# A change to a kernel

A Trainium2 kernel in raw Bass. Each change is traced through the code before it is run; then its result is given, and at the end why.

## The inputs

From the reference program:

~~~python
kernel_name = 'mk_gnn_preln_d1_gnn_r64_70a215'
_drawn_inputs = setup_inputs
def setup_inputs(seed: int=0):
    np.random.seed(seed)
    _w = jnp.asarray
    def _rec_inputs():
        import jax
        import jax.numpy as jnp
        _gk = jax.random.key(seed)
        x = -0.000202 + 1 * jax.random.normal(jax.random.fold_in(_gk, 1), (100000, 64), jnp.float32)
        _s = jax.random.randint(jax.random.fold_in(_gk, 2), (25000,), 0, 100000, jnp.int32)
        _d = jax.random.randint(jax.random.fold_in(_gk, 3), (25000,), 0, 100000, jnp.int32)
        _loop = jnp.arange(100000, dtype=jnp.int32)
        src = jnp.concatenate([_s, _d, _loop])
        dst = jnp.concatenate([_d, _s, _loop])
        _o = jnp.argsort(dst, stable=True)
        src = src[_o]
        dst = dst[_o]
        return (x, src, dst)
    x, src, dst = _rec_inputs()
    def _L0_gnn_setup():
        import jax, jax.numpy as jnp
        import numpy as np
        N = 100000
        D = 64
        H = 128
        E = 25000
        key = jax.random.key(seed)
        k_nodes, k_edges, k_w1, k_w2 = jax.random.split(key, 4)
        nodes = jax.random.normal(k_nodes, (N, D), dtype=jnp.float32)
        edges = jax.random.randint(k_edges, (E, 2), 0, N, dtype=jnp.int32)
        W1 = jax.random.normal(k_w1, (2 * D, H), dtype=jnp.float32) * (1.0 / np.sqrt(2 * D))
        b1 = jnp.zeros((H,), dtype=jnp.float32)
        W2 = jax.random.normal(k_w2, (H, D), dtype=jnp.float32) * (1.0 / np.sqrt(H))
        b2 = jnp.zeros((D,), dtype=jnp.float32)
        return {'nodes': nodes, 'edges': edges, 'W1': W1, 'b1': b1, 'W2': W2, 'b2': b2}
    _L0_gnn_all = _L0_gnn_setup()
    _L0_gnn_in = {k: v for k, v in _L0_gnn_all.items() if k in ('W1', 'b1', 'W2', 'b2')}
    del _L0_gnn_all
    return {'x': x, 'src': src, 'dst': dst, 'L0_gnn_W1': _L0_gnn_in['W1'], 'L0_gnn_b1': _L0_gnn_in['b1'], 'L0_gnn_W2': _L0_gnn_in['W2'], 'L0_gnn_b2': _L0_gnn_in['b2']}
def setup_inputs(seed=0):
    import zlib
    import numpy as np
    out = dict(_drawn_inputs(seed))
    spreads = {'L0_gnn_b1': (0.0, 0.1), 'L0_gnn_b2': (0.0, 0.1)}
    factors = {}
    for name, (base, spread) in spreads.items():
        noise = np.random.default_rng([zlib.crc32(name.encode()), seed]).standard_normal(out[name].shape)
        drawn = base * np.exp(spread * noise) if base else spread * noise
        out[name] = jnp.asarray(drawn.astype(out[name].dtype))
    for name, factor in factors.items():
        out[name] = (out[name] * factor).astype(out[name].dtype)
    return out
~~~

## The kernel

This version passes the check below. Parts that the changes do not touch are left out, as marked.

~~~python
from contextlib import ExitStack
import concourse.bass as bass
from concourse import mybir
F32 = mybir.dt.float32
BF16 = mybir.dt.bfloat16
I32 = mybir.dt.int32
ALU = mybir.AluOpType
ACT = mybir.ActivationFunctionType
AX = mybir.AxisListType
P = 128
BANK = 512
ENDS = 2
TILES = 2
SLOTS = TILES * ENDS
PER_ROUND = 2
PARTS = 3
EPS = 1e-5
FAR = 1 << 23
def gnn_layer(
    nc: bass.Bass,
    x: bass.AP,
    src: bass.AP,
# ... lines 23 to 28 left out
):
    N, D = x.shape
    E = src.shape[0]
    H = W1.shape[1]
    assert H == P and 2 * D == P
    ROUND = PER_ROUND * TILES
    COLS = -(-E // P)
    COLS += -COLS % ROUND
    LAST = E - (P - 1) * COLS
    assert 1 < LAST <= COLS
    BITS = COLS.bit_length()
    assert N << BITS < 1 << 31
    BLOCKS = -(-(COLS + 4 * TILES) * ENDS // P)
    WIDE = BLOCKS * P // ENDS
    R = 8
    CHUNK = P * R
    NCH = -(-N // CHUNK)
    NCH += NCH % 2
    OVER = NCH * CHUNK - N
    assert 0 <= OVER <= CHUNK
    LEAST = NCH + 2
    MOST = COLS // ROUND
    assert LEAST < MOST
    SPREAD = 2 * ROUND
    TAIL = LEAST * ROUND - SPREAD
    TAIL_W = WIDE - TAIL
    TAIL_BLOCK = TAIL * ENDS // P
    assert (TAIL + SPREAD) * ENDS <= (TAIL_BLOCK + 1) * P and P * TAIL_W < 1 << 24
    FILL = 25
    NF = N // (P * FILL)
    REST = N - NF * P * FILL
    REST_P = 32
    REST_R = REST // REST_P
    assert REST_P * REST_R == REST and REST_R <= FILL
    FC = 2
    FB = 3
    STEPS = (NCH - FC) // FC
    assert STEPS % FB == 0 and NCH % FC == 0
    acc = nc.dram_tensor("accumulator", [N + ENDS * P, D], F32).ap()
    dense = nc.dram_tensor("dense", [NCH * CHUNK, D], F32).ap()
    tile_rows = nc.dram_tensor("tile_rows", [WIDE * ENDS, P], F32).ap()
    tail_rows = nc.dram_tensor("tail_rows", [P * TAIL_W, ENDS], F32).ap()
    with ExitStack() as ctx:
        def sb(name, shape, dt=F32):
            return ctx.enter_context(nc.sbuf_tensor(name, shape, dt))
        def sem(name):
            return ctx.enter_context(nc.semaphore(name))
        ident = sb("ident", [P, P])
        ones = sb("ones", [P, P])
        before = sb("before", [P, P], BF16)
# ... lines 79 to 82 left out
        w1 = sb("w1", [P, H])
        w1x = sb("w1x", [P, H])
        w1s = sb("w1s", [P, H])
        w2 = sb("w2", [P, D])
        b1c = sb("b1c", [P, 1])
        b2r = sb("b2r", [P, D])
        b2s = sb("b2s", [1, SLOTS, D])
        s_raw = sb("s_raw", [P, COLS], I32)
        d_raw = sb("d_raw", [P, COLS], I32)
        d_next = sb("d_next", [P, COLS], I32)
        loop_e = sb("loop_e", [P, COLS])
        drop = sb("drop", [P, COLS])
        keep = sb("keep", [P, COLS])
# ... lines 96 to 122 left out
        s_idx = [sb(f"s_idx{u}", [P, SLOTS], I32) for u in range(2)]
        rows = [sb(f"rows{u}", [P, SLOTS, D]) for u in range(2)]
        upd = [sb(f"upd{u}", [P, SLOTS, D]) for u in range(2)]
        ends = [sb(f"ends{u}", [P, SLOTS, P]) for u in range(2)]
        same = [sb(f"same{u}", [P, SLOTS, P], BF16) for u in range(2)]
        seen = [sb(f"seen{u}", [P, TILES, 3, P], BF16) for u in range(2)]
        dup = sb("dup", [P, SLOTS])
        away = sb("away", [P, SLOTS])
        e_sum = sb("e_sum", [P, SLOTS])
        e_cen = sb("e_cen", [P, SLOTS, D])
        e_sq = sb("e_sq", [P, SLOTS, D])
        e_var = sb("e_var", [P, SLOTS])
        e_std = sb("e_std", [P, SLOTS])
        e_inv = sb("e_inv", [P, SLOTS])
        e_h = sb("e_h", [P, SLOTS, D])
# ... lines 138 to 155 left out
        bank = [ctx.enter_context(nc.psum_tensor(f"bank{b}", [P, BANK], F32)) for b in range(8)]
        E_TURN, E_HID, E_MSG, E_UPD, N_TURN, N_HID, N_MSG = bank[0], bank[1], bank[2], bank[3], bank[4], bank[5:7], bank[7]
# ... lines 158 to 164 left out
        list_turned = sem("list_turned")
        list_copied = sem("list_copied")
        list_stored = sem("list_stored")
        tail_summed = sem("tail_summed")
        tail_steps = sem("tail_steps")
        tail_idx_set = sem("tail_idx_set")
        tail_stored = sem("tail_stored")
        tail_in = sem("tail_in")
        tail_turned = sem("tail_turned")
        tail_copied = sem("tail_copied")
        filled = sem("filled")
        rounds_set = sem("rounds_set")
        root_table = sem("root_table")
        g_idx_set = sem("g_idx_set")
        gathered = [sem(f"gathered{u}") for u in range(2)]
        added = [sem(f"added_{n}") for n in ("src", "dst")]
        pool_steps = sem("pool_steps")
        scattered = sem("scattered")
        all_scattered = sem("all_scattered")
        ends_in = [sem(f"ends_in{u}") for u in range(2)]
        same_set = sem("same_set")
        seen_set = sem("seen_set")
        dup_set = sem("dup_set")
        away_set = sem("away_set")
        s_idx_set = sem("s_idx_set")
        e_summed = sem("e_summed")
        e_centred = sem("e_centred")
        e_squared = sem("e_squared")
        e_var_set = sem("e_var_set")
        e_std_set = sem("e_std_set")
        e_inv_set = sem("e_inv_set")
# ... lines 196 to 223 left out
        f_in = [sem(f"f_in{b}") for b in range(FB)]
        f_stored = [sem(f"f_stored{b}") for b in range(FB)]
        f_out_set = sem("f_out_set")
        COUNTED = 7
        FILL_MADE = COUNTED + 5
        KEPT = FILL_MADE + 6
        FITS = 2
        LISTED = KEPT + 3 + 4 * BITS + 7
        SETUP_DONE = LISTED + 4 + 2
        N_FILLS = NF + 1
        ALL_WEIGHTS = 16 * 6
        ALL_CONSTS = 9
        GROUPS = [list(range(b, min(b + 4, BLOCKS))) for b in range(0, BLOCKS, 4)]
        assert len(GROUPS) <= 6
        block = ctx.enter_context(nc.Block())
        def flat(a):
            return a.rearrange("p s d -> p (s d)")
        def each(a):
            return a.unsqueeze(2).to_broadcast([a.shape[0], a.shape[1], D])
        def columns(k, first):
            return flat(edges[:, bass.ds(k * ROUND + first, TILES), :])
        def by_tile(a):
            return a[:].rearrange("p (t e) q -> p t e q", e=ENDS)
        def by_tile_column(k, first):
            return edges[:, bass.ds(k * ROUND + first, TILES), :]
        def by_end(a, end):
            return a[:].rearrange("p (t e) -> p t e", e=ENDS)[:, :, end]
        def messages():
            return E_MSG[:, 0:SLOTS * D].rearrange("p (s d) -> p s d", s=SLOTS)
        def more_rounds(engine):
            engine.wait_ge(rounds_set, 1)
            return engine.value_load(rounds_i[0:1, 0:1], min_val=0, max_val=MOST - LEAST)
        @block.sync
        def _(sp):
            sp.wait_ge(padded, 3)
            for raw, first in ((s_raw, src), (d_raw, dst)):
                for lo, hi in ((0, 112), (112, P - 1)):
                    sp.dma_start(raw[lo:hi, :], first[lo * COLS:hi * COLS].rearrange("(p n) -> p n", n=COLS)
                                 ).then_inc(lists_in, 16)
                sp.dma_start(raw[P - 1:P, 0:LAST], first[(P - 1) * COLS:E][None, :]).then_inc(lists_in, 16)
            for lo, hi in ((0, 112), (112, P - 1)):
                sp.dma_start(d_next[lo:hi, :], dst[lo * COLS + 1:hi * COLS + 1].rearrange("(p n) -> p n", n=COLS)
                             ).then_inc(lists_in, 16)
            sp.dma_start(d_next[P - 1:P, 0:LAST - 1], dst[(P - 1) * COLS + 1:E][None, :]).then_inc(lists_in, 16)
            sp.wait_ge(setup, FILL_MADE)
            for c in range(NF):
                sp.dma_start(acc[c * P * FILL:(c + 1) * P * FILL, :].rearrange("(p r) d -> p r d", p=P),
                             b2_fill[:]).then_inc(filled, 16)
            sp.dma_start(acc[NF * P * FILL:N, :].rearrange("(p r) d -> p r d", p=REST_P),
                         b2_fill[0:REST_P, 0:REST_R]).then_inc(filled, 16)
            sp.wait_ge(setup, LISTED)
            sp.dma_start(tail_rows.rearrange("(p n) e -> p n e", p=P), edges[:, TAIL:, :]).then_inc(tail_stored, 16)
            def load_ends(u, first_row):
                sp.dma_start(flat(ends[u][:]),
                             tile_rows[bass.ds(first_row, SLOTS), :].rearrange("s q -> (s q)").partition_broadcast(P)
                             ).then_inc(ends_in[u], 16)
            def load_x(first):
                sp.dma_start(nx[:], x[bass.ds(first, CHUNK), :].rearrange("(p r) d -> p r d", p=P)).then_inc(n_in, 16)
            def sp_round(k, load, old):
                for u in range(2):
                    sp.wait_ge(same_set, k * 2 + (u + 1))
# ... lines 285 to 309 left out
            sp.wait_ge(all_scattered, 1)
            def load_step(b, first):
                for to, whence, at in ((fs, acc, first), (fn, dense, first + OVER)):
                    sp.dma_start(to[b][:], whence[bass.ds(at, FC * CHUNK), :].rearrange("(c p r) d -> p c r d", p=P, c=FC)
                                 ).then_inc(f_in[b], 16)
# ... lines 315 to 321 left out
            with sp.Fori(1, STEPS // FB) as k:
                for b in range(FB):
                    sp.wait_ge(f_stored[b], k * 16 + (16 if b == 0 else 0))
                    load_step(b, k * (FC * FB * CHUNK) + (FC * b * CHUNK - OVER))
            sp.wait_ge(f_stored[0], 16 * (STEPS // FB + 1))
            load_step(0, FC * STEPS * CHUNK - OVER)
        @block.gpsimd
        def _(pool):
            nc.gpsimd.memset(zeros[:], 0.0).then_inc(zeroed, 1)
            nc.gpsimd.memset(ones[:], 1.0).then_inc(consts, 1)
            nc.gpsimd.memset(eps[:], EPS).then_inc(consts, 1)
            pool.wait_ge(consts, 1)
            nc.gpsimd.affine_select(out=ident[:], in_=ones[:], compare_op=ALU.is_equal, fill=0.0, base=0,
                                    pattern=[[-1, P]], channel_multiplier=1).then_inc(consts, 1)
            nc.gpsimd.affine_select(out=before[:], in_=ones[:], compare_op=ALU.is_gt, fill=0.0, base=0,
                                    pattern=[[-1, P]], channel_multiplier=1).then_inc(consts, 1)
            nc.gpsimd.iota(column[:], [[1, COLS]], base=0, channel_multiplier=0,
                           allow_small_or_imprecise_dtypes=True).then_inc(consts, 1)
            nc.gpsimd.iota(spare[:], [[0, TILES], [P, ENDS]], base=N, channel_multiplier=1,
                           allow_small_or_imprecise_dtypes=True).then_inc(consts, 1)
            nc.gpsimd.iota(rank[:], [[P, SPREAD]], base=0, channel_multiplier=1,
                           allow_small_or_imprecise_dtypes=True).then_inc(consts, 1)
            nc.gpsimd.iota(stay[:], [[1, SPREAD]], base=0, channel_multiplier=TAIL_W,
                           allow_small_or_imprecise_dtypes=True).then_inc(consts, 1)
            nc.gpsimd.iota(none[:], [[0, 1]], base=TAIL_W - 1, channel_multiplier=TAIL_W,
                           allow_small_or_imprecise_dtypes=True).then_inc(consts, 1)
            pool.wait_ge(zeroed, 1)
            for end in range(ENDS):
                pool.dma_start(acc[N + end * P:N + (end + 1) * P, :], zeros[:, end, :]).then_inc(added[end], 16)
            pool.sem_inc(scattered, 1)
            def gather(u, s):
                pool.indirect_dma_start(
                    out=rows[u][:, s, :], out_offset=None, in_=x[:, :],
                    in_offset=bass.IndirectOffsetOnAxis(ap=g_idx[u][:, s:s + 1], axis=0)).then_inc(gathered[u], 16)
            def scatter_tile(u, t, k):
                if t == 0:
                    pool.wait_ge(e_upd_set, k * 2 + (u + 1))
                    pool.wait_ge(s_idx_set, k * 2 + (u + 1))
                    pool.sem_inc(pool_steps, 1)
                done = k * (16 * ROUND) + 16 * (u * TILES + t + 1)
                for end in range(ENDS):
                    pool.wait_ge(added[end], done)
                pool.sem_inc(pool_steps, 1)
                for end in range(ENDS):
                    s = ENDS * t + end
                    pool.indirect_dma_start(
                        out=acc[:, :], out_offset=bass.IndirectOffsetOnAxis(ap=s_idx[u][:, s:s + 1], axis=0),
                        in_=upd[u][:, s, :], in_offset=None, compute_op=ALU.add).then_inc(added[end], 16)
                if t == 0:
                    pool.sem_inc(scattered, 1)
            more = more_rounds(pool)
            for i in range(3):
                pool.wait_ge(g_idx_set, i + 1)
                if i == 2:
                    pool.wait_ge(e_centred, 1)
                for s in range(SLOTS):
                    gather(i % 2, s)
                if i == 1:
                    pool.wait_ge(tail_idx_set, 1)
                    pool.wait_ge(tail_stored, 16)
                    pool.wait_ge(list_turned, len(GROUPS))
                    pool.sem_inc(pool_steps, 1)
                    for c in range(SPREAD):
                        pool.indirect_dma_start(
                            out=edges[:, TAIL + c, :], out_offset=None, in_=tail_rows[:, :],
                            in_offset=bass.IndirectOffsetOnAxis(ap=row_i[:, c:c + 1], axis=0)).then_inc(tail_in, 16)
            pool.wait_ge(filled, 16 * N_FILLS)
            with pool.Fori(0, more + (LEAST - 1)) as k:
                for u in range(2):
                    pool.wait_ge(g_idx_set, k * 2 + (u + 4))
                    pool.wait_ge(e_centred, k * 2 + (u + 2))
                    pool.sem_inc(pool_steps, 1)
                    for t in range(TILES):
                        for end in range(ENDS):
                            gather(1 - u, ENDS * t + end)
                        scatter_tile(u, t, k)
            for u in range(2):
                for t in range(TILES):
                    scatter_tile(u, t, more + (LEAST - 1))
            for i in range(ENDS):
                pool.wait_ge(added[i], more * (16 * ROUND) + 16 * (LEAST * ROUND + 1))
            pool.sem_inc(all_scattered, 1)
        @block.scalar
        def _(act):
            act.dma_start(w1[:], W1).then_inc(weights_in, 16)
            act.dma_start(w1x[0:D, :], W1[D:2 * D, :]).then_inc(weights_in, 16)
            act.dma_start(w1x[D:2 * D, :], W1[0:D, :]).then_inc(weights_in, 16)
            act.dma_start(w2[:], W2).then_inc(weights_in, 16)
            act.dma_start(b1c[:], b1[:, None]).then_inc(weights_in, 16)
            act.dma_start(b2r[:], b2.partition_broadcast(P)).then_inc(weights_in, 16)
            act.wait_ge(consts, ALL_CONSTS)
            nc.scalar.activation(root_of[:], eps[:], ACT.Sqrt).then_inc(root_table, 1)
# ... lines 414 to 422 left out
            def square_pair(m):
                act.wait_ge(e_centred, m)
                nc.scalar.activation(e_sq[:], e_cen[:], ACT.Square).then_inc(e_squared, 1)
            def root_pair(m):
                act.wait_ge(e_var_set, m)
                nc.scalar.activation(e_std[:], e_var[:], ACT.Sqrt, bias=eps[:], scale=1.0 / D).then_inc(e_std_set, 1)
            def turn_pair(m):
                act.wait_ge(e_turned, m)
                nc.scalar.copy(e_hT[:], E_TURN[:, 0:TILES * P]).then_inc(e_hT_set, 1)
            def part_pair(which, whole, ready, n):
                act.wait_ge(ready, n)
                nc.scalar.copy(e_part[:, which], whole).then_inc(e_part_set, 1)
            def sum_pair(v, m):
                act.wait_ge(scattered, m)
                act.wait_ge(e_upd_made, m)
                nc.scalar.copy(flat(upd[v][:]), E_UPD[:, 0:SLOTS * D]).then_inc(e_upd_set, 1)
            def act_slot(u, k, new, first=False):
                n, m = k * 2 + (u + 1), k * 2 + (u + 2)
                if not first:
                    sum_pair(1 - u, k * 2 + u)
                square_pair(m)
                root_pair(m)
                act.wait_ge(e_hid_made, n)
                nc.scalar.activation(e_hid[:].rearrange("p e t n -> p (e t n)"), E_HID[:], ACT.Relu,
                                     bias=b1c[:]).then_inc(e_hid_set, 1)
                if new and u == 1:
                    act.wait_ge(n_turned, k + 1)
                    nc.scalar.copy(n_hT[:], N_TURN[:]).then_inc(n_hT_set, 1)
                turn_pair(m)
                if new and u == 0:
                    act.wait_ge(n_centred, k + 1)
                    nc.scalar.activation(n_sq[:], n_cen[:], ACT.Square).then_inc(n_squared, 1)
                part_pair(0, messages(), e_msg_made, n)
                if new and u == 0:
                    act.wait_ge(n_var_set, k + 1)
                    nc.scalar.activation(n_std[:], n_var[:], ACT.Sqrt, bias=eps[:], scale=1.0 / D
                                         ).then_inc(n_std_set, 1)
                for half in range(2):
                    if new and u == 1:
                        act.wait_ge(n_hid_made, k * 2 + (half + 1))
                        nc.scalar.activation(n_hid[:, half], N_HID[half][:], ACT.Relu, bias=b1c[:]
                                             ).then_inc(n_hid_set, 1)
                    if half == 0:
                        part_pair(1, e_rest[:], e_rest_set, n)
# ... lines 467 to 473 left out
            act.wait_ge(list_stored, 16 * len(GROUPS))
            nc.scalar.copy(turned_list[:, TAIL_BLOCK, :], E_TURN[:, TILES * P:(TILES + 1) * P]).then_inc(tail_copied, 1)
            act.wait_ge(tail_copied, 1)
            act.dma_start(tile_rows[TAIL_BLOCK * P:(TAIL_BLOCK + 1) * P, :], turned_list[:, TAIL_BLOCK, :]
# ... lines 478 to 484 left out
            sum_pair(1, more * PER_ROUND + LEAST * PER_ROUND)
            def store_step(b, first, count):
                act.wait_ge(f_out_set, count)
                act.dma_start(out[bass.ds(first, FC * CHUNK), :].rearrange("(c p r) d -> p c r d", p=P, c=FC),
                              fs[b][:]).then_inc(f_stored[b], 16)
# ... lines 490 to 500 left out
            for b in range(FB):
                act.wait_ge(f_stored[b], 16 * (STEPS // FB + (2 if b == 0 else 0)))
        @block.vector
        def _(dve):
            count = [0]
            def step(ins):
                count[0] += 1
                ins.then_inc(setup, 1)
                dve.wait_ge(setup, count[0])
# ... lines 510 to 560 left out
            tail_count = [0]
            def tail_step(ins):
                tail_count[0] += 1
                ins.then_inc(tail_steps, 1)
                dve.wait_ge(tail_steps, tail_count[0])
            dve.wait_ge(tail_summed, 1)
# ... lines 567 to 571 left out
                                         ALU.add, ALU.max))
            step(nc.vector.tensor_scalar(rounds_f[:, 0:1], fits[0:1, :], -1.0, 1.0, ALU.mult, ALU.add))
            step(nc.vector.tensor_tensor(rounds_i[:, 1:2], rounds_f[:, 1:2], rounds_f[:, 0:1], ALU.mult))
            nc.vector.tensor_scalar(rounds_i[:, 0:1], rounds_i[:, 1:2], ROUND.bit_length() - 1, None,
                                    ALU.arith_shift_right).then_inc(rounds_set, 1)
            step(nc.vector.tensor_tensor(w1s[:], w1[:], w1x[:], ALU.add))
            step(nc.vector.tensor_copy(b2s[:], b2r[0:1, :].unsqueeze(1).to_broadcast([1, SLOTS, D])))
            assert count[0] == SETUP_DONE
            def prepare(u, cols):
                nc.vector.tensor_scalar(g_idx[u][:], cols, float(N - 1), None, ALU.min).then_inc(g_idx_set, 1)
            def centre_pair(u, m, between=None):
                nc.vector.tensor_reduce(e_sum[:], rows[u][:], AX.X, ALU.add).then_inc(e_summed, 1)
                if between:
                    between()
                dve.wait_ge(e_summed, m)
                nc.vector.scalar_tensor_tensor(out=e_cen[:], in0=each(e_sum[:]), scalar=-1.0 / D, in1=rows[u][:],
                                               op0=ALU.mult, op1=ALU.add).then_inc(e_centred, 1)
            def var_pair(m):
                dve.wait_ge(e_squared, m)
                nc.vector.tensor_reduce(e_var[:], e_sq[:], AX.X, ALU.add).then_inc(e_var_set, 1)
            def node_pair(m):
                dve.wait_ge(e_std_set, m)
                nc.vector.reciprocal(e_inv[:], e_std[:]).then_inc(e_inv_set, 1)
                dve.wait_ge(e_inv_set, m)
                nc.vector.scalar_tensor_tensor(out=e_h[:], in0=e_cen[:], scalar=0.0, in1=each(e_inv[:]),
                                               op0=ALU.max, op1=ALU.mult).then_inc(e_h_set, 1)
            def dve_slot(u, k, new, old):
                n, m = k * 2 + (u + 1), k * 2 + (u + 2)
                dve.wait_ge(ends_in[u], k * 16 + 16)
                nc.vector.tensor_tensor(seen[u][:, :, 2], by_tile(ends[u])[:, :, 0],
                                        by_tile_column(k, u * TILES)[:, :, 1].unsqueeze(2).to_broadcast([P, TILES, P]),
                                        ALU.is_equal).then_inc(seen_set, 1)
                nc.vector.tensor_tensor(same[u][:], ends[u][:],
# ... lines 605 to 607 left out
                def ahead():
                    dve.wait_ge(same_set, n)
                    nc.vector.tensor_tensor(seen[u][:, :, 0:2], by_tile(same[u]),
                                            before[:].unsqueeze(1).unsqueeze(1).to_broadcast([P, TILES, ENDS, P]),
                                            ALU.mult).then_inc(seen_set, 1)
                centre_pair(1 - u, m, between=ahead)
                dve.wait_ge(seen_set, k * 4 + (2 * u + 2))
                nc.vector.tensor_reduce(by_end(dup, 1), seen[u][:, :, 1:3].rearrange("p t c q -> p t (c q)"), AX.X,
                                        ALU.add).then_inc(dup_set, 1)
                var_pair(m)
                nc.vector.tensor_reduce(by_end(dup, 0), seen[u][:, :, 0], AX.X, ALU.add).then_inc(dup_set, 1)
                dve.wait_ge(e_turned, n)
                node_pair(m)
                if new and u == 0:
                    dve.wait_ge(n_in, k * 16 + 16)
                    nc.vector.tensor_reduce(n_sum[:], nx[:], AX.X, ALU.add).then_inc(n_summed, 1)
                dve.wait_ge(dup_set, k * 4 + (2 * u + 2))
                nc.vector.scalar_tensor_tensor(out=away[:], in0=dup[:], scalar=0.0, in1=spare[:],
                                               op0=ALU.is_gt, op1=ALU.mult).then_inc(away_set, 1)
                if new and u == 0:
                    dve.wait_ge(n_summed, k + 1)
                    nc.vector.scalar_tensor_tensor(out=n_cen[:], in0=each(n_sum[:]), scalar=-1.0 / D, in1=nx[:],
                                                   op0=ALU.mult, op1=ALU.add).then_inc(n_centred, 1)
                if old and u == 1:
                    dve.wait_ge(n_msg_made, k)
                    dve.wait_ge(n_out_free, k)
                    nc.vector.scalar_tensor_tensor(out=n_out[:], in0=N_MSG[:].rearrange("p (r d) -> p r d", r=R),
                                                   scalar=flags[:, 2:3], in1=n_xh[:], op0=ALU.mult,
                                                   op1=ALU.add).then_inc(n_out_set, 1)
                prepare(1 - u, columns(k, (u + 3) * TILES))
                if new and u == 0:
                    dve.wait_ge(n_squared, k + 1)
                    nc.vector.tensor_reduce(n_var[:], n_sq[:], AX.X, ALU.add).then_inc(n_var_set, 1)
                dve.wait_ge(e_msg_made, n)
                dve.wait_ge(e_part_set, k * 4 + (2 * u + 1))
                nc.vector.tensor_tensor(e_rest[:], messages(), e_part[:, 0], ALU.subtract).then_inc(e_rest_set, 1)
                if new and u == 0:
                    dve.wait_ge(n_std_set, k + 1)
                    nc.vector.reciprocal(n_inv[:], n_std[:]).then_inc(n_inv_set, 1)
                    dve.wait_ge(n_inv_set, k + 1)
                    nc.vector.scalar_tensor_tensor(out=n_h[:], in0=n_cen[:], scalar=0.0, in1=each(n_inv[:]),
                                                   op0=ALU.max, op1=ALU.mult).then_inc(n_h_set, 1)
                if new and u == 1:
                    dve.wait_ge(n_h_set, k + 1)
                    if old:
                        dve.wait_ge(n_out_set, k)
                    nc.vector.tensor_tensor(n_xh[:], nx[:], n_h[:], ALU.add).then_inc(n_xh_set, 1)
                dve.wait_ge(e_rest_set, n)
                dve.wait_ge(e_part_set, k * 4 + (2 * u + 2))
                nc.vector.tensor_tensor(e_part[:, 2], e_rest[:], e_part[:, 1], ALU.subtract).then_inc(e_split_set, 1)
                dve.wait_ge(away_set, n)
                dve.wait_ge(scattered, n)
                nc.vector.tensor_tensor(s_idx[u][:], columns(k, u * TILES), away[:], ALU.max).then_inc(s_idx_set, 1)
            def deal_tail():
                tail_step(nc.vector.tensor_tensor(ended[:], tail_end[:].unsqueeze(1).to_broadcast([P, SPREAD, P]),
                                                  rank[:].unsqueeze(2).to_broadcast([P, SPREAD, P]), ALU.is_le))
                tail_step(nc.vector.tensor_reduce(whose[:], ended[:], AX.X, ALU.add))
                tail_step(nc.vector.tensor_tensor(ended_at[:], tail_end[:].unsqueeze(1).to_broadcast([P, SPREAD, P]),
                                                  ended[:], ALU.mult))
                tail_step(nc.vector.tensor_reduce(its_first[:], ended_at[:], AX.X, ALU.max))
                tail_step(nc.vector.scalar_tensor_tensor(out=row[:], in0=whose[:], scalar=float(TAIL_W), in1=rank[:],
                                                         op0=ALU.mult, op1=ALU.add))
                tail_step(nc.vector.tensor_tensor(row[:], row[:], its_first[:], ALU.subtract))
                tail_step(nc.vector.tensor_scalar(row_is[:], rank[:], tail_end[:, P - 1:P], None, ALU.is_lt))
                tail_step(nc.vector.scalar_tensor_tensor(out=row[:], in0=row[:], scalar=none[:], in1=row_is[:],
                                                         op0=ALU.subtract, op1=ALU.mult))
                tail_step(nc.vector.tensor_scalar(row[:], row[:], none[:], None, ALU.add))
                tail_step(nc.vector.tensor_tensor(row[:], row[:], stay[:], ALU.subtract))
                tail_step(nc.vector.scalar_tensor_tensor(out=row[:], in0=row[:], scalar=fits[:], in1=stay[:],
                                                         op0=ALU.mult, op1=ALU.add))
                nc.vector.tensor_copy(row_i[:], row[:]).then_inc(tail_idx_set, 1)
            more = more_rounds(dve)
            for i in range(3):
                if i == 2:
                    deal_tail()
                    dve.wait_ge(gathered[0], 16 * SLOTS)
                    centre_pair(0, 1)
                prepare(i % 2, flat(edges[:, i * TILES:(i + 1) * TILES, :]))
            var_pair(1)
            node_pair(1)
            for u in range(2):
                dve_slot(u, 0, True, False)
            dve.wait_ge(tail_in, 16 * SPREAD)
            with dve.Fori(1, NCH) as k:
                for u in range(2):
                    dve_slot(u, k, True, True)
            for u in range(2):
                dve_slot(u, NCH, False, True)
            with dve.Fori(NCH + 1, more + LEAST) as k:
                for u in range(2):
                    dve_slot(u, k, False, False)
            def sum_step(b, landed):
                dve.wait_ge(f_in[b], landed)
                nc.vector.tensor_tensor(fs[b][:], fs[b][:], fn[b][:], ALU.add).then_inc(f_out_set, 1)
            for t in range(FB):
                sum_step(t, 64 if t == 0 else 32)
            with dve.Fori(1, STEPS // FB) as k:
                for b in range(FB):
# ... lines 706 to 708 left out
        def _(pe):
            pe.wait_ge(consts, ALL_CONSTS)
            pe.wait_ge(setup, COUNTED)
            nc.tensor.matmul(bank[7][:, 0:2], ones[:], counts[:], start=True, stop=True).then_inc(sums, 1)
            pe.wait_ge(setup, KEPT)
            nc.tensor.transpose(bank[6][0:1, 0:P], kept[:], ident[:]).then_inc(sums, 1)
            nc.tensor.matmul(bank[5][:, 0:P], tail_n[:], upto[:], start=True, stop=True).then_inc(tail_summed, 1)
            pe.wait_ge(setup, LISTED)
            for n, group in enumerate(GROUPS):
                for b in group:
                    last = nc.tensor.transpose(bank[n][:, (b % 4) * P:(b % 4 + 1) * P],
                                               flat(edges[:, b * P // ENDS:(b + 1) * P // ENDS, :]), ident[:])
                last.then_inc(list_turned, 1)
            pe.wait_ge(weights_in, ALL_WEIGHTS)
            pe.wait_ge(setup, SETUP_DONE)
            pe.wait_ge(list_copied, len(GROUPS))
            def turn_pair(m):
                pe.wait_ge(e_h_set, m)
                for t in range(TILES):
                    last = nc.tensor.transpose(E_TURN[:, t * P:(t + 1) * P],
                                               flat(e_h[:, ENDS * t:ENDS * (t + 1), :]), ident[:])
                last.then_inc(e_turned, 1)
            def turn_chunk(k):
                pe.wait_ge(n_h_set, k + 1)
                for r in range(R // 2):
                    last = nc.tensor.transpose(N_TURN[:, r * P:(r + 1) * P], flat(n_h[:, 2 * r:2 * r + 2, :]), ident[:])
                last.then_inc(n_turned, 1)
            def hidden_chunk(k):
                pe.wait_ge(n_hT_set, k + 1)
                for half in range(2):
                    part = slice(half * D, half * D + D)
                    nc.tensor.matmul(N_HID[half][:], w1s[part, :], n_hT[part, :], start=True, stop=True
                                     ).then_inc(n_hid_made, 1)
            def message_chunk(k, half):
                pe.wait_ge(n_hid_set, k * 2 + (half - 1))
                for r in range(R // 2):
                    o = (2 * r + half) * D
                    last = nc.tensor.matmul(N_MSG[:, o:o + D], n_hid[:, half, r * P:(r + 1) * P], w2[:],
                                            start=True, stop=True)
                if half == 1:
                    last.then_inc(n_msg_made, 1)
            def sum_pair(v, n):
                pe.wait_ge(e_split_set, n)
                pe.wait_ge(same_set, n)
                pe.wait_ge(seen_set, n * 2)
                for t in range(TILES):
                    src_s, dst_s = ENDS * t, ENDS * t + 1
                    for s, terms in ((src_s, ((same[v][:, src_s, :], src_s), (seen[v][:, t, 2, :], dst_s))),
                                     (dst_s, ((same[v][:, dst_s, :], dst_s),))):
                        for i, (shares, whose) in enumerate(terms):
                            for part in range(PARTS):
                                last = nc.tensor.matmul(E_UPD[:, s * D:(s + 1) * D], shares, e_part[:, part, whose, :],
                                                        start=(i == 0 and part == 0),
                                                        stop=(i == len(terms) - 1 and part == PARTS - 1))
                last.then_inc(e_upd_made, 1)
            def pe_slot(u, k, new, old, first=False):
                n, m = k * 2 + (u + 1), k * 2 + (u + 2)
                if not first:
                    sum_pair(1 - u, k * 2 + u)
                pe.wait_ge(e_hT_set, n)
                for end, w in enumerate((w1, w1x)):
                    last = nc.tensor.matmul(E_HID[:, end * TILES * P:(end + 1) * TILES * P], w[:], e_hT[:],
                                            start=True, stop=True)
                last.then_inc(e_hid_made, 1)
                if old and u == 0:
                    message_chunk(k, 0)
                if new and u == 1:
                    turn_chunk(k)
                turn_pair(m)
                nc.tensor.matmul(E_MSG[:, 0:SLOTS * D], ones[0:1, :], b2s[:].rearrange("p s d -> p (s d)"),
                                 start=True, stop=False)
                pe.wait_ge(e_hid_set, n)
                for t in range(TILES):
                    for end in range(ENDS):
                        s = ENDS * t + end
                        last = nc.tensor.matmul(E_MSG[:, s * D:(s + 1) * D], e_hid[:, end, t, :], w2[:],
                                                start=False, stop=(s == SLOTS - 1))
                last.then_inc(e_msg_made, 1)
                if old and u == 0:
                    message_chunk(k, 1)
                if new and u == 1:
                    hidden_chunk(k)
            more = more_rounds(pe)
            turn_pair(1)
            for u in range(2):
                pe_slot(u, 0, True, False, first=(u == 0))
            pe.wait_ge(tail_in, 16 * SPREAD)
            pe.wait_ge(e_hT_set, PER_ROUND + 1)
            nc.tensor.transpose(E_TURN[:, TILES * P:(TILES + 1) * P],
                                flat(edges[:, TAIL_BLOCK * P // ENDS:(TAIL_BLOCK + 1) * P // ENDS, :]), ident[:]
                                ).then_inc(tail_turned, 1)
            pe.wait_ge(tail_copied, 1)
            with pe.Fori(1, NCH) as k:
                for u in range(2):
# ... lines 803 to 809 left out
_INS = ["x", "src", "dst", "L0_gnn_W1", "L0_gnn_b1", "L0_gnn_W2", "L0_gnn_b2"]
def kernel(**inputs):
# ... lines 812 to 817 left out
    for name in _INS:
        a = _np.ascontiguousarray(inputs[name])
        arrays[f"in_{name}_dram"] = a
        args.append(nc.dram_tensor(f"in_{name}_dram", a.shape, _mybir.dt.from_np(a.dtype), kind="ExternalInput").ap())
    out = nc.dram_tensor("out_dram", arrays["in_x_dram"].shape, _mybir.dt.float32, kind="ExternalOutput").ap()
# ... lines 823 to 826 left out
~~~

## The check

Each version is built for the chip and then run in the instruction-level simulator with its race detector on. The run must end, and the outputs must be finite and agree with the reference within bounds. A version can fail by a data race, a semaphore race, a deadlock, NaN or inf, wrong values, a read of memory that it has not written, or a refusal by the build. The simulator fills memory that was never written with NaN and refuses most reads of bytes that still belong to an earlier tile.

## Change 1, to the kernel above

~~~diff
--- before.py
+++ after.py
@@ -47,6 +47,7 @@
     OVER = NCH * CHUNK - N
     assert 0 <= OVER <= CHUNK
     LEAST = NCH + 2
+    AHEAD = 2 * PER_ROUND
     MOST = COLS // ROUND
     assert LEAST < MOST
     SPREAD = 2 * ROUND
@@ -86,7 +87,11 @@
         w2 = sb("w2", [P, D])
         b1c = sb("b1c", [P, 1])
         b2r = sb("b2r", [P, D])
-        b2s = sb("b2s", [1, SLOTS, D])
+        b2_part = sb("b2_part", [P, PARTS, D], BF16)
+        b2_rest = sb("b2_rest", [P, D])
+        b2_own = sb("b2_own", [P, D])
+        b2s = sb("b2s", [P, SLOTS, D], BF16)
+        ones_b = sb("ones_b", [P, P], BF16)
         s_raw = sb("s_raw", [P, COLS], I32)
         d_raw = sb("d_raw", [P, COLS], I32)
         d_next = sb("d_next", [P, COLS], I32)
@@ -128,6 +133,7 @@
         seen = [sb(f"seen{u}", [P, TILES, 3, P], BF16) for u in range(2)]
         dup = sb("dup", [P, SLOTS])
         away = sb("away", [P, SLOTS])
+        goal = [sb(f"goal{u}", [P, SLOTS]) for u in range(2)]
         e_sum = sb("e_sum", [P, SLOTS])
         e_cen = sb("e_cen", [P, SLOTS, D])
         e_sq = sb("e_sq", [P, SLOTS, D])
@@ -168,6 +174,7 @@
         tail_summed = sem("tail_summed")
         tail_steps = sem("tail_steps")
         tail_idx_set = sem("tail_idx_set")
+        b2_steps = sem("b2_steps")
         tail_stored = sem("tail_stored")
         tail_in = sem("tail_in")
         tail_turned = sem("tail_turned")
@@ -186,6 +193,7 @@
         seen_set = sem("seen_set")
         dup_set = sem("dup_set")
         away_set = sem("away_set")
+        goal_set = sem("goal_set")
         s_idx_set = sem("s_idx_set")
         e_summed = sem("e_summed")
         e_centred = sem("e_centred")
@@ -227,9 +235,9 @@
         COUNTED = 7
         FILL_MADE = COUNTED + 5
         KEPT = FILL_MADE + 6
-        FITS = 2
+        B2_DONE = 6 + PARTS
         LISTED = KEPT + 3 + 4 * BITS + 7
-        SETUP_DONE = LISTED + 4 + 2
+        SETUP_DONE = LISTED + 4 + 1
         N_FILLS = NF + 1
         ALL_WEIGHTS = 16 * 6
         ALL_CONSTS = 9
@@ -361,19 +369,17 @@
                 done = k * (16 * ROUND) + 16 * (u * TILES + t + 1)
                 for end in range(ENDS):
                     pool.wait_ge(added[end], done)
-                pool.sem_inc(pool_steps, 1)
+                pool.sem_inc(scattered if t == 0 else pool_steps, 1)
                 for end in range(ENDS):
                     s = ENDS * t + end
                     pool.indirect_dma_start(
                         out=acc[:, :], out_offset=bass.IndirectOffsetOnAxis(ap=s_idx[u][:, s:s + 1], axis=0),
                         in_=upd[u][:, s, :], in_offset=None, compute_op=ALU.add).then_inc(added[end], 16)
-                if t == 0:
-                    pool.sem_inc(scattered, 1)
             more = more_rounds(pool)
-            for i in range(3):
+            for i in range(AHEAD):
                 pool.wait_ge(g_idx_set, i + 1)
-                if i == 2:
-                    pool.wait_ge(e_centred, 1)
+                if i >= 2:
+                    pool.wait_ge(e_centred, i - 1)
                 for s in range(SLOTS):
                     gather(i % 2, s)
                 if i == 1:
@@ -386,18 +392,22 @@
                             out=edges[:, TAIL + c, :], out_offset=None, in_=tail_rows[:, :],
                             in_offset=bass.IndirectOffsetOnAxis(ap=row_i[:, c:c + 1], axis=0)).then_inc(tail_in, 16)
             pool.wait_ge(filled, 16 * N_FILLS)
-            with pool.Fori(0, more + (LEAST - 1)) as k:
+            def pool_pair(u, k, load=True):
+                if load:
+                    pool.wait_ge(g_idx_set, k * 2 + (u + AHEAD + 1))
+                    pool.wait_ge(e_centred, k * 2 + (u + AHEAD - 1))
+                    pool.sem_inc(pool_steps, 1)
+                for t in range(TILES):
+                    if load:
+                        for end in range(ENDS):
+                            gather(u, ENDS * t + end)
+                    scatter_tile(u, t, k)
+            with pool.Fori(0, more + (LEAST - AHEAD // PER_ROUND)) as k:
                 for u in range(2):
-                    pool.wait_ge(g_idx_set, k * 2 + (u + 4))
-                    pool.wait_ge(e_centred, k * 2 + (u + 2))
-                    pool.sem_inc(pool_steps, 1)
-                    for t in range(TILES):
-                        for end in range(ENDS):
-                            gather(1 - u, ENDS * t + end)
-                        scatter_tile(u, t, k)
-            for u in range(2):
-                for t in range(TILES):
-                    scatter_tile(u, t, more + (LEAST - 1))
+                    pool_pair(u, k)
+            for k in range(LEAST - AHEAD // PER_ROUND, LEAST):
+                for u in range(2):
+                    pool_pair(u, more + k, load=(k * PER_ROUND + u + AHEAD == LEAST * PER_ROUND))
             for i in range(ENDS):
                 pool.wait_ge(added[i], more * (16 * ROUND) + 16 * (LEAST * ROUND + 1))
             pool.sem_inc(all_scattered, 1)
@@ -438,8 +448,6 @@
                 nc.scalar.copy(flat(upd[v][:]), E_UPD[:, 0:SLOTS * D]).then_inc(e_upd_set, 1)
             def act_slot(u, k, new, first=False):
                 n, m = k * 2 + (u + 1), k * 2 + (u + 2)
-                if not first:
-                    sum_pair(1 - u, k * 2 + u)
                 square_pair(m)
                 root_pair(m)
                 act.wait_ge(e_hid_made, n)
@@ -448,6 +456,8 @@
                 if new and u == 1:
                     act.wait_ge(n_turned, k + 1)
                     nc.scalar.copy(n_hT[:], N_TURN[:]).then_inc(n_hT_set, 1)
+                if not first:
+                    sum_pair(1 - u, k * 2 + u)
                 turn_pair(m)
                 if new and u == 0:
                     act.wait_ge(n_centred, k + 1)
@@ -575,7 +585,6 @@
             nc.vector.tensor_scalar(rounds_i[:, 0:1], rounds_i[:, 1:2], ROUND.bit_length() - 1, None,
                                     ALU.arith_shift_right).then_inc(rounds_set, 1)
             step(nc.vector.tensor_tensor(w1s[:], w1[:], w1x[:], ALU.add))
-            step(nc.vector.tensor_copy(b2s[:], b2r[0:1, :].unsqueeze(1).to_broadcast([1, SLOTS, D])))
             assert count[0] == SETUP_DONE
             def prepare(u, cols):
                 nc.vector.tensor_scalar(g_idx[u][:], cols, float(N - 1), None, ALU.min).then_inc(g_idx_set, 1)
@@ -595,7 +604,11 @@
                 dve.wait_ge(e_inv_set, m)
                 nc.vector.scalar_tensor_tensor(out=e_h[:], in0=e_cen[:], scalar=0.0, in1=each(e_inv[:]),
                                                op0=ALU.max, op1=ALU.mult).then_inc(e_h_set, 1)
-            def dve_slot(u, k, new, old):
+            def aim_pair(v, m):
+                dve.wait_ge(goal_set, m)
+                dve.wait_ge(scattered, m)
+                nc.vector.tensor_copy(s_idx[v][:], goal[v][:]).then_inc(s_idx_set, 1)
+            def dve_slot(u, k, new, old, first=False):
                 n, m = k * 2 + (u + 1), k * 2 + (u + 2)
                 dve.wait_ge(ends_in[u], k * 16 + 16)
                 nc.vector.tensor_tensor(seen[u][:, :, 2], by_tile(ends[u])[:, :, 0],
@@ -656,8 +669,9 @@
                 dve.wait_ge(e_part_set, k * 4 + (2 * u + 2))
                 nc.vector.tensor_tensor(e_part[:, 2], e_rest[:], e_part[:, 1], ALU.subtract).then_inc(e_split_set, 1)
                 dve.wait_ge(away_set, n)
-                dve.wait_ge(scattered, n)
-                nc.vector.tensor_tensor(s_idx[u][:], columns(k, u * TILES), away[:], ALU.max).then_inc(s_idx_set, 1)
+                nc.vector.tensor_tensor(goal[u][:], columns(k, u * TILES), away[:], ALU.max).then_inc(goal_set, 1)
+                if not first:
+                    aim_pair(1 - u, k * 2 + u)
             def deal_tail():
                 tail_step(nc.vector.tensor_tensor(ended[:], tail_end[:].unsqueeze(1).to_broadcast([P, SPREAD, P]),
                                                   rank[:].unsqueeze(2).to_broadcast([P, SPREAD, P]), ALU.is_le))
@@ -676,17 +690,36 @@
                 tail_step(nc.vector.scalar_tensor_tensor(out=row[:], in0=row[:], scalar=fits[:], in1=stay[:],
                                                          op0=ALU.mult, op1=ALU.add))
                 nc.vector.tensor_copy(row_i[:], row[:]).then_inc(tail_idx_set, 1)
+            def part_b2():
+                done = [0]
+                def b2_step(ins):
+                    done[0] += 1
+                    ins.then_inc(b2_steps, 1)
+                    dve.wait_ge(b2_steps, done[0])
+                b2_step(nc.vector.tensor_copy(ones_b[:], ones[:]))
+                b2_step(nc.vector.tensor_copy(b2_part[:, 0], b2r[:]))
+                b2_step(nc.vector.tensor_tensor(b2_rest[:], b2r[:], b2_part[:, 0], ALU.subtract))
+                b2_step(nc.vector.tensor_copy(b2_part[:, 1], b2_rest[:]))
+                b2_step(nc.vector.tensor_tensor(b2_part[:, 2], b2_rest[:], b2_part[:, 1], ALU.subtract))
+                b2_step(nc.vector.tensor_scalar(b2_own[:], b2_part[:, 0], ident[:, 0:1], None, ALU.mult))
+                for part in range(1, PARTS):
+                    b2_step(nc.vector.scalar_tensor_tensor(out=b2_own[:], in0=b2_part[:, part],
+                                                           scalar=ident[:, part:part + 1], in1=b2_own[:],
+                                                           op0=ALU.mult, op1=ALU.add))
+                b2_step(nc.vector.tensor_copy(b2s[:], b2_own[:].unsqueeze(1).to_broadcast([P, SLOTS, D])))
+                assert done[0] == B2_DONE
             more = more_rounds(dve)
             for i in range(3):
                 if i == 2:
                     deal_tail()
+                    part_b2()
                     dve.wait_ge(gathered[0], 16 * SLOTS)
                     centre_pair(0, 1)
                 prepare(i % 2, flat(edges[:, i * TILES:(i + 1) * TILES, :]))
             var_pair(1)
             node_pair(1)
             for u in range(2):
-                dve_slot(u, 0, True, False)
+                dve_slot(u, 0, True, False, first=(u == 0))
             dve.wait_ge(tail_in, 16 * SPREAD)
             with dve.Fori(1, NCH) as k:
                 for u in range(2):
@@ -696,6 +729,7 @@
             with dve.Fori(NCH + 1, more + LEAST) as k:
                 for u in range(2):
                     dve_slot(u, k, False, False)
+            aim_pair(1, more * PER_ROUND + LEAST * PER_ROUND)
             def sum_step(b, landed):
                 dve.wait_ge(f_in[b], landed)
                 nc.vector.tensor_tensor(fs[b][:], fs[b][:], fn[b][:], ALU.add).then_inc(f_out_set, 1)
@@ -763,20 +797,21 @@
                 last.then_inc(e_upd_made, 1)
             def pe_slot(u, k, new, old, first=False):
                 n, m = k * 2 + (u + 1), k * 2 + (u + 2)
-                if not first:
-                    sum_pair(1 - u, k * 2 + u)
                 pe.wait_ge(e_hT_set, n)
                 for end, w in enumerate((w1, w1x)):
                     last = nc.tensor.matmul(E_HID[:, end * TILES * P:(end + 1) * TILES * P], w[:], e_hT[:],
                                             start=True, stop=True)
                 last.then_inc(e_hid_made, 1)
+                if not first:
+                    sum_pair(1 - u, k * 2 + u)
                 if old and u == 0:
                     message_chunk(k, 0)
                 if new and u == 1:
                     turn_chunk(k)
                 turn_pair(m)
-                nc.tensor.matmul(E_MSG[:, 0:SLOTS * D], ones[0:1, :], b2s[:].rearrange("p s d -> p (s d)"),
-                                 start=True, stop=False)
+                if first:
+                    pe.wait_ge(b2_steps, B2_DONE)
+                nc.tensor.matmul(E_MSG[:, 0:SLOTS * D], ones_b[0:PARTS, :], flat(b2s[0:PARTS]), start=True, stop=False)
                 pe.wait_ge(e_hid_set, n)
                 for t in range(TILES):
                     for end in range(ENDS):
~~~

### Trace

1. Hunks, in order.
- `AHEAD = 2 * PER_ROUND` = 4.
- `b2s` goes from fp32 [1,4,64] to bf16 [128,4,64]; new `b2_part`, `b2_rest`, `b2_own`, `ones_b`.
- New `goal[2]`; new semaphores `b2_steps`, `goal_set`.
- `FITS` dropped, `B2_DONE` added, `SETUP_DONE` one lower.
- Pool: at t == 0 `scattered` is incremented before the two scatters rather than after them; four pairs are gathered ahead instead of three; loop and epilogue are recut.
- ACT and PE: `sum_pair` moves later in the slot.
- DVE: `s_idx` is written one slot late, through `goal` and `aim_pair`.
- DVE `part_b2` is added; the bias matmul becomes bf16 with K = 3.

2. Numbers: E = 150000, COLS = 1172, ROUND = 4, NCH = 98, LEAST = 100. Pairs are numbered q from 1, with buffer (q-1)%2. Slot n handles pair n.

3. Does the early `scattered` increment free buffers too soon? Pair q at t == 0 first waits both `added[end]` at 16*(2(q-1)+1), which covers the zero fill and both tiles of every pair up to q-1. Then `scattered` becomes q+1. `sum_pair(v, m)` and `aim_pair(v, m)` wait for m, so pair m-1 has passed its waits and pairs up to m-2 have landed. The buffer's last user was m-2. Moving the increment ahead of pair q's own DMAs leaves that meaning intact, and m = 1 is met by the initial `pool.sem_inc(scattered, 1)`.

4. Gathers, first trips. i = 2 waits `g_idx_set` 3 and `e_centred` 1. i = 3 waits `g_idx_set` 4, from `prepare` in slot 1, and `e_centred` 2, from slot 1's `centre_pair(1, 2)`. That slot needs only pair 2, gathered at i = 1. In the loop, pair q = 2k+u+1 gathers pair q+4 into `rows[u]`, the right parity. It waits `g_idx_set` q+4, and DVE has made n+3 after slot n, so slot q+1 satisfies it. It also waits `e_centred` q+2, the last holder of `rows[u]`. The read of `rows[u]` by `e_sum` is earlier on DVE than that increment.

5. Last trips: the loop covers k up to more+97, then k = 98, 99. `load` is true only where 2k+u+4 == 200, that is k = 98, u = 0, which gathers pair 2*more+201. Before, the last was q+3 with q = 2*more+198, the same pair. DVE's last centring is m = 2*more+201. Scatters still number 2*more+200 pairs, matching the final `added` wait. The wait lines on `gathered` inside `dve_slot` are left out; the number and order of gathers per buffer are unchanged.

6. Could `g_idx` be overwritten while a gather still reads it? Slot n's `prepare` writes pair n+3 over pair n+1, whose rows slot n centres. The wait that would show this is in the omitted part; the `prepare` timing itself is unaltered, and pair n+1 is now issued earlier, not later.

7. `goal`: slot n writes `goal[u]`; slot n+1 runs `aim_pair` on it after `dve.wait_ge(goal_set, m)`; slot n+2 rewrites it behind its own `dve.wait_ge(away_set, n)`, whose increment comes from a DVE instruction issued after that `aim_pair`. k=0,u=1 aims pair 1; u=0,k=1 aims pair 2; after the loops pair 2*more+200 is aimed. Every pair gets exactly one `s_idx_set`.

8. Is there a cycle through the late `s_idx`? The end of slot n waits `scattered` n-1, so pool pair n-2 must begin. That needs `s_idx_set` n-2 (end of DVE slot n-1), `g_idx_set` n+2 and `e_centred` n (both slot n-1), and `e_upd_set` n-2 (ACT slot n-1). All of these lie one slot back. ACT in slot n waits the same `scattered` n-1. In slot 2 the value is 1, already there. No cycle arises.

9. The moved `sum_pair` on PE. It writes E_UPD, bank 3, which ACT copied for pair n-2 in slot n-1. PE waits `e_split_set` n-1; DVE gave that after `e_part_set` of slot n-1, and ACT issues those parts after its own `sum_pair(n-2)`, also at its new place. So the bank is ordered. `e_part` is rewritten only after `e_msg_made` n, which PE issues after `sum_pair(n-1)`. E_MSG of slot n follows `e_split_set` n-1, so its readers are done. `same` and `seen` are rewritten in DVE slot n+1, after the `e_msg_made` n wait, hence after PE has used them.

10. The ACT move. Square and root now run before the copy; they wait `e_centred` and `e_var_set`, and DVE reads `e_sq` and `e_std` of the earlier pair before producing those. With u = 1, ACT waits `n_turned`, which PE gives after its `sum_pair`; PE there waits only `e_split_set` of the previous slot and DVE's `n_h_set`. `e_hid_made` now precedes `sum_pair`, and ACT's hidden step precedes its copy, so the orders agree. E_HID is rewritten after `e_hT_set` n+1, which follows the ReLU read.

11. `part_b2`: `b2_step` calls are ones_b, part 0, rest, part 1, part 2, own, two more own, b2s: nine, equal to 6 + PARTS. Each waits the preceding one. `ident` and `ones` are ordered by the printed `tail_summed` wait, since PE waited `consts` at 9 before that matmul. `b2r` is loaded under `weights_in`; DVE's wait on it is in omitted lines, but the removed `tensor_copy` read the same tensor earlier on DVE.

12. Values: partition p < 3 of `b2_own` keeps only part p through the identity columns. Three bf16 pieces of 8 significant bits rebuild the fp32 bias, and `ones_b[0:PARTS]` sums them. The bf16 matmul has `start=True` over the E_MSG columns and the fp32 ones add after it; the Trainium skill's PSUM page says accumulation goes by `has_written` bits in an fp32 bank, not by operand dtype. Both operands are bf16, start at partition 0 and give 256 columns, within a bank.

13. The first read of `b2s` by PE waits `b2_steps` at `B2_DONE` under `first`, true for u = 0, k = 0; later reads follow in order. `part_b2` precedes DVE slot 1, which PE's `turn_pair(2)` needs anyway.

14. Setup count: one `step` removed, constant one lower, so the assert holds. `FITS` has no use in the printed lines; omitted lines cannot be checked. Space grows by under 1 KiB per partition, two semaphores are added, small.

15. Weighing: the riskiest new access is the delayed `s_idx[v]` write against scatters still reading it, closed by `dve.wait_ge(scattered, m)` behind both `added` waits. Next is bank 3, closed by `e_split_set`. No fault was found; the forecast is a pass, with residual doubt over omitted lines.

Verdict before the run: it passes the check (chance of passing: 86 in 100).

### Result

The version passed the check.

## Why change 1 passed

A near version deadlocked:

~~~text
DeadlockException: Deadlock detected!
simulate(): machine quiescent with 32 timeline(s) still parked — deadlock:
  core 0 I-1520: parked on SemWait { wait: SyncWait { sync_type: semaphore, id: 122, ant_name: Some("gathered0"), wait_mode: sem_ge_reg, wait_value: None, wait_reg: Some("DVE_tmp_1517") }, receive_overhead_ns: 7 }
  core 0 I-1961: parked on SemWait { wait: SyncWait { sync_type: semaphore, id: 143, ant_name: Some("e_h_set"), wait_mode: sem_ge_reg, wait_value: None, wait_reg: Some("PE_tmp_1958") }, receive_overhead_ns: 29 }
[cut]
~~~

From that version to this one:

~~~diff
--- before.py
+++ after.py
@@ -393,17 +393,20 @@
                             in_offset=bass.IndirectOffsetOnAxis(ap=row_i[:, c:c + 1], axis=0)).then_inc(tail_in, 16)
             pool.wait_ge(filled, 16 * N_FILLS)
-            with pool.Fori(0, more + (LEAST - AHEAD // PER_ROUND)) as k:
-                for u in range(2):
+            def pool_pair(u, k, load=True):
+                if load:
                     pool.wait_ge(g_idx_set, k * 2 + (u + AHEAD + 1))
                     pool.wait_ge(e_centred, k * 2 + (u + AHEAD - 1))
                     pool.sem_inc(pool_steps, 1)
-                    for t in range(TILES):
+                for t in range(TILES):
+                    if load:
                         for end in range(ENDS):
                             gather(u, ENDS * t + end)
-                        scatter_tile(u, t, k)
+                    scatter_tile(u, t, k)
+            with pool.Fori(0, more + (LEAST - AHEAD // PER_ROUND)) as k:
+                for u in range(2):
+                    pool_pair(u, k)
             for k in range(LEAST - AHEAD // PER_ROUND, LEAST):
                 for u in range(2):
-                    for t in range(TILES):
-                        scatter_tile(u, t, more + k)
+                    pool_pair(u, more + k, load=(k * PER_ROUND + u + AHEAD == LEAST * PER_ROUND))
             for i in range(ENDS):
                 pool.wait_ge(added[i], more * (16 * ROUND) + 16 * (LEAST * ROUND + 1))
~~~

The gather count had to stay the same although the lead grew to `AHEAD` = 4 pairs. DVE centres pair `m = k * 2 + (u + 2)`. With its last `k` = more + 99 and `u` = 1, the last pair is 2·more + 201, one beyond the 2·more + 200 pairs that are scattered.

The Pool loop ends at `k` = more + 97, where `u` = 1 gathers pair 2·more + 200. The missing pair is issued in the epilogue: `load=(k * PER_ROUND + u + AHEAD == LEAST * PER_ROUND)` is true only at `k` = 98, `u` = 0 (196 + 0 + 4 = 200). Its index and buffer waits, `g_idx_set` 2·more + 201 and `e_centred` 2·more + 199, are met by DVE slot 2·more + 198.

The near version had the same loop, but its epilogue only called `scatter_tile(u, t, more + k)`. Pair 2·more + 201 is odd and belongs to buffer 0, so I-1520 parked on `gathered0`. DVE then never gave the last `e_h_set`, on which I-1961 parked. The registers' values are not printed, so the exact pair is likely rather than shown.

The deciding rule comes from the code: every waited increment needs an issued gather.

The trace in hindsight. The forecast was right. Step 5 decided it: it recounted the last gather as pair 2*more+201 and matched it to DVE's last centring, exactly what the near version lacked. Step 10 is false where it says PE "waits only `e_split_set` of the previous slot and DVE's `n_h_set`": `sum_pair` also has `pe.wait_ge(same_set, n)` and `pe.wait_ge(seen_set, n * 2)`; both count the previous slot's pair, so its order still stands.

Steps 5, 6, 11 and 14 named left-out lines: the `gathered` waits, the `g_idx` overwrite, the `weights_in` wait and any use of `FITS`. The pass settles these for the check; the chip was not run.

To carry over. When a software pipeline's lead is lengthened and its loop shortened, compare the last item the consumer waits for, including one read ahead and never used, with the last item that loop and epilogue together issue.
